# A change to a kernel

A Trainium2 kernel in raw Bass. Each change is traced through the code before it is run; then its result is given, and at the end why.

## The inputs

From the reference program:

~~~python
kernel_name = 'mk_flamingo_gated_d1_seqx_r8_f94d82'
~~~

The reference program's inputs, by name, type and shape:

~~~text
x: float32 [64, 128, 128]
ctx_1024: float32 [64, 77, 128]
g_xattn: float32 [1]
g_ffn: float32 [1]
L0_xattn_Wk: float32 [128, 128]
L0_xattn_Wq: float32 [128, 128]
L0_xattn_Wv: float32 [128, 128]
L0_ffn_sim_matrix: float32 [128, 16]
L0_ffn_gates: float32 [16]
L0_ffn_q_proj: float32 [16, 128, 128]
L0_ffn_k_proj: float32 [16, 128, 128]
L0_ffn_v_proj: float32 [16, 128, 128]
L0_ffn_o_proj: float32 [16, 128, 128]
~~~

## The kernel

This version passes the check below. Parts that the changes do not touch are left out, as marked.

~~~python
from contextlib import ExitStack
import concourse.bass as bass
from concourse import mybir
ALU = mybir.AluOpType
ACT = mybir.ActivationFunctionType
F32 = mybir.dt.float32
F16 = mybir.dt.float16
U32 = mybir.dt.uint32
I32 = mybir.dt.int32
AX_X = mybir.AxisListType.X
P = 128
G = 4
Q, K, V, O = range(4)
EPS = 1e-5
X_UP = 4096.0
W_UP = 16384.0
W_SLOTS = 4
F_SLOTS = 4
Z_SLOTS = 8
G_SLOTS = 3
LEAD = 4
O_READY = 7
Y_FIRST = 8
GATE_STEPS = 12
EXP_AT = 8
QUAD = 4
PAIRS_Y = 8
def flamingo_gated_moe_attention(nc, x, ctx_in, g_xattn, g_ffn, Wk, Wq, Wv, sim_matrix, gates,
                                 q_proj, k_proj, v_proj, o_proj, out):
    B, T, C = x.shape
    _, S, _ = ctx_in.shape
    E = sim_matrix.shape[1]
    assert T == P and C == P and E == 16 and B % G == 0
    NG = B // G
    N = G * P
    X_LOADS = [0, G, 2 * G, B // 4, B // 2, 3 * B // 4, B]
    RSQRT_C = float(P) ** -0.5
    PAIRS = E // 2
    with ExitStack() as ctx:
        def sb(name, shape, dt=F32):
            return ctx.enter_context(nc.sbuf_tensor(name, shape, dt))
        def psum(name):
            return ctx.enter_context(nc.psum_tensor(name, [P, N], F32))
        def sem(name):
            return ctx.enter_context(nc.semaphore(name))
        x_all = sb("x_all", [P, B, C])
# ... lines 47 to 117 left out
        w_out = sb("w_out", [P, 2, E, G])
        wT = sb("wT", [E * G, P])
        w_rows = nc.dram_tensor("w_rows", [NG, E * G, P], F32, kind="Internal").ap()
# ... lines 121 to 123 left out
        v_sb = sb("v_sb", [P, G, P])
# ... lines 125 to 128 left out
        rs_d = sb("rs_d", [P, G])
        pcT = sb("pcT", [P, N])
        oT = sb("oT", [P, 2, 2, N], F16)
        y_end = sb("y_end", [P, 4, QUAD, P])
        acc = [psum("acc_q"), psum("acc_k"), psum("acc_v")]
        y0 = psum("y0")
        x2T_p = psum("x2T_p")
        oT_p = psum("oT_p")
        m0 = psum("m0")
        m1 = psum("m1")
# ... lines 139 to 175 left out
        x1_done = sem("x1_done")
# ... lines 177 to 202 left out
        v_tok_sb = sem("v_tok_sb")
# ... lines 204 to 208 left out
        cpT_sb = sem("cpT_sb")
        oT_ps = sem("oT_ps")
        oT_hi_done = sem("oT_hi_done")
        oT_lo_done = sem("oT_lo_done")
        w_out_done = sem("w_out_done")
        y_ps = sem("y_ps")
        y_added = sem("y_added")
        y_end_ps = sem("y_end_ps")
        y_end_scaled = sem("y_end_scaled")
        y_end_added = sem("y_end_added")
        block = ctx.enter_context(nc.Block())
        def wait(eng, s, count):
            if count > 0:
                eng.wait_ge(s, count)
        def cap(groups):
            return min(groups, NG)
        def has(g):
            return 0 <= g < NG
        def passes(eng, body):
            for i in range(-2, NG + 2):
                body(i)
        def zq_at(i, s):
            g, e = (i, s + LEAD) if s < E - LEAD else (i + 1, s - E + LEAD)
            return [(g, e)] if has(g) else []
        Y_BANKS = (y0, oT_p)
        END_Y_BANKS = ((acc[Q], acc[K]), (acc[V], x2T_p))
        END_BANKS = ((y0, oT_p, m0, m1), (acc[Q], acc[K], acc[V], x2T_p))
        def end_fill(g, p):
            return g == NG - 2 and p >= PAIRS_Y // 2
        def y_at(i, s):
            if s % 2 == 1 or i >= NG:
                return []
            g, p = (i - 1, (s - Y_FIRST) // 2) if s >= Y_FIRST else (i - 2, (s + E - Y_FIRST) // 2)
            return [(g, p)] if has(g) else []
        def y_banks(g, p):
            return END_Y_BANKS[p % 2] if end_fill(g, p) else Y_BANKS
        def wait_zq_low(eng, g, e):
            wait(eng, zq_lo_pool, E * g + e + 1)
        def wait_used(eng, g, e, used, last):
            if e == E - 1:
                wait(eng, last, g + 1)
            else:
                wait(eng, used, (E - 1) * g + e + 1)
        def before(g, e, slots):
            return (g, e - slots) if e >= slots else (g - 1, E + e - slots)
        def rows(t, g, b):
            return t[:, bass.ds(G * g + b, 1), :].rearrange("p a c -> p (a c)")
        def tok(b):
            return slice(b * P, (b + 1) * P)
        HIGH_AT = [(-1, 2), (-1, 4), (-1, 8), (0, 1)]
        LOW_AT = [(-1, 7), (-1, 9), (-1, 10), (0, 3)]
        @block.sync
        def _(sp):
            x_v = x.rearrange("b n c -> n b c")
            c_v = ctx_in.rearrange("b s c -> s b c")
            o_v = out.rearrange("b n c -> n b c")
            def load_x(c):
                seqs = slice(X_LOADS[c], X_LOADS[c + 1])
                sp.dma_start(x_all[:, seqs, :], x_v[:, seqs, :]).then_inc(x_in[c], 16)
            load_x(0)
            sp.dma_start(ctx_g[:], c_v[:, 0:G, :]).then_inc(ctx_loaded, 16)
            sp.dma_start(wq_sb[:], Wq).then_inc(kq_in, 16)
            sp.dma_start(wk_sb[:], Wk).then_inc(kq_in, 16)
            for m, w in enumerate((q_proj, k_proj, v_proj, o_proj)):
                sp.dma_start(stage[:, m], w.rearrange("e c h -> c e h")).then_inc(proj_in[m], 16)
                if m == 0:
                    load_x(1)
            for c in range(2, len(X_LOADS) - 1):
                load_x(c)
            def load_context(g):
                sp.wait_ge(ctxT_ps, g)
                sp.dma_start(ctx_g[:], c_v[:, bass.ds(G * g, G), :]).then_inc(ctx_loaded, 16)
            def weight_rows(g):
                wait(sp, wT_sb, g + 1)
                sp.dma_start(w_rows[bass.ds(g, 1)].rearrange("a r n -> (a r) n"), wT[:]).then_inc(w_rows_in, 16)
                wait(sp, w_rows_in, 16 * g + 16)
            def spread(g, j, ring, done, full_done):
                wait(sp, full_done, E * g + 2 * (j - W_SLOTS + 1))
                src = w_rows[bass.ds(g, 1), 2 * G * j:2 * G * (j + 1), :].rearrange("a r n -> (a r n)")
                sp.dma_start(ring[:, j % W_SLOTS].rearrange("p e n -> p (e n)"),
                             src.partition_broadcast(P)).then_inc(done[j % W_SLOTS], 16)
            def spread_q(g, j):
                if has(g):
                    spread(g, j, wq_bc, wq_in, zq_full_done)
            def store(g):
                if g < NG - 1:
                    wait(sp, y_added, 8 * PAIRS_Y * (g + 1))
                else:
                    wait(sp, y_added, 8 * PAIRS_Y * g + 4 * PAIRS_Y)
                    wait(sp, y_end_added, 4 * PAIRS_Y)
                sp.dma_start(o_v[:, bass.ds(G * g, G), :], x_all[:, bass.ds(G * g, G), :]).then_inc(out_stored, 16)
            def body(i):
                g1, g2, gc, gd = i + 2, i + 1, i - 1, i - 2
                for s in range(E):
                    if s in (2, 4):
                        spread_q(i, PAIRS - 2 + s // 4)
                    if s == 7 and has(g1 + 1):
                        load_context(g1 + 1)
                    if s == 9 and has(g2):
                        weight_rows(g2)
                        for j in range(3):
                            spread_q(g2, j)
                    if s == 12:
                        spread_q(g2, 3)
                    if s == 8 and has(gd):
                        store(gd)
                    if s == 14:
                        spread_q(g2, 4)
                    if s == 15:
                        spread_q(g2, 5)
            passes(sp, body)
            sp.wait_ge(out_stored, 16 * NG)
        @block.gpsimd
        def _(pool):
            nc.gpsimd.memset(ident[:], 0.0).then_inc(pool_set, 1)
            nc.gpsimd.memset(ones[:], 1.0)
            nc.gpsimd.memset(w_new[:], 0.0)
            nc.gpsimd.memset(minus_half[:], -0.5)
            nc.gpsimd.memset(plus_half[:], 0.5)
            nc.gpsimd.iota(iota_i[:], pattern=[[1, E]], base=0, channel_multiplier=0).then_inc(pool_set, 1)
            pool.wait_ge(pool_set, 2)
            nc.gpsimd.affine_select(out=ident[:], in_=ident[:], compare_op=ALU.not_equal, fill=1.0, base=0,
                                    pattern=[[-1, P]], channel_multiplier=1).then_inc(consts, 1)
            def setup_norms():
                pool.wait_ge(prep_dve, 3)
                nc.gpsimd.tensor_tensor(sim_nrm[:], sim_sq[:], plus_half[:], ALU.pow).then_inc(nrm_root, 1)
            def first_rstd(g):
                wait(pool, bn1_done, 2 * g + 2)
                wait(pool, xn_done, g)
                nc.gpsimd.tensor_scalar(shift1[:], mv1[:, :, 0], -1.0, None, ALU.mult)
                nc.gpsimd.tensor_scalar(rstd1[:], mv1[:, :, 1], EPS, None, ALU.add).then_inc(rstd1_step, 1)
                wait(pool, rstd1_step, 3 * g + 1)
                nc.gpsimd.tensor_tensor(rstd1[:], rstd1[:], minus_half[:], ALU.pow).then_inc(rstd1_step, 1)
                wait(pool, rstd1_step, 3 * g + 2)
                nc.gpsimd.tensor_tensor(shift1[:], shift1[:], rstd1[:], ALU.mult).then_inc(rstd1_step, 1)
            def second_rstd(g):
                wait(pool, bn2_done, 2 * g + 2)
                wait(pool, x2_done, g)
                nc.gpsimd.tensor_scalar(shift2[:], mv2[:, :, 0], -1.0, None, ALU.mult)
                nc.gpsimd.tensor_scalar(rstd2[:], mv2[:, :, 1], EPS, None, ALU.add).then_inc(rstd2_step, 1)
                wait(pool, rstd2_step, 3 * g + 1)
                nc.gpsimd.tensor_tensor(rstd2[:], rstd2[:], minus_half[:], ALU.pow).then_inc(rstd2_step, 1)
                wait(pool, rstd2_step, 3 * g + 2)
                nc.gpsimd.tensor_tensor(shift2[:], shift2[:], rstd2[:], ALU.mult).then_inc(rstd2_step, 1)
            def second_norm(g):
                wait(pool, rnorm_done, g)
                nc.gpsimd.tensor_scalar(norm2[:], mv2[:, :, 1], float(C), None, ALU.mult).then_inc(norm_step, 1)
                wait(pool, norm_step, 3 * g + 1)
                nc.gpsimd.tensor_tensor(norm2[:], norm2[:], plus_half[:, 0:G], ALU.pow).then_inc(norm_step, 1)
                wait(pool, norm_step, 3 * g + 2)
                nc.gpsimd.tensor_tensor(norm2[:], norm2[:], rstd2[:], ALU.mult).then_inc(norm_step, 1)
            def zq_low(g, e):
                wait(pool, zq_hi_done, E * g + e + 1)
                nc.gpsimd.tensor_tensor(zq[:, 1, e % Z_SLOTS, :], zq_full[:, e % F_SLOTS, :],
                                        zq[:, 0, e % Z_SLOTS, :], ALU.subtract).then_inc(zq_lo_pool, 1)
            def y_end_add(k):
                g = NG - 1
                for j in range(QUAD):
                    for b in range(2):
                        n = 2 * (QUAD * k + j) + b
                        wait(pool, y_end_scaled, 2 * k + b + 1)
                        wait(pool, y_end_added, n - 1)
                        nc.gpsimd.tensor_tensor(rows(x_all, g, 2 + b), y_end[:, 2 * (k % 2) + b, j, :],
                                                rows(x_all, g, 2 + b), ALU.add).then_inc(y_end_added, 1)
            def body(i):
                g1, g2 = i + 2, i + 1
                if i == -2:
                    first_rstd(0)
                    setup_norms()
                for s in range(E):
                    if s == 0 and has(g2):
                        second_rstd(g2)
                    for g, e in zq_at(i, s):
                        zq_low(g, e)
                    if s == 1 and has(g2):
                        second_norm(g2)
                    if s == 11 and has(g1 + 1):
                        first_rstd(g1 + 1)
                    if i == NG and s >= E - QUAD:
                        y_end_add(s - E + QUAD)
            passes(pool, body)
        @block.scalar
        def _(act):
# ... lines 392 to 402 left out
            act.wait_ge(prep_pe, 2)
            nc.scalar.activation(m_kq[:], acc[Q][:, 0:P], ACT.Copy).then_inc(m_kq_done, 1)
            nc.scalar.activation(wvT[:], acc[K][:, 0:P], ACT.Copy, scale=tanh_x[:]).then_inc(wvT_done, 1)
            def weight_high(m):
                act.wait_ge(prep_dve, 5)
                nc.scalar.activation(w_hi[:, m], stage[:, m], ACT.Copy, scale=w_up[:, m:m + 1]).then_inc(hi_done, 1)
            def zq_high(g, e):
                wait(act, zq_full_done, E * g + e + 1)
                wait_used(act, *before(g, e, Z_SLOTS), zq_used, acc_ps[V])
                nc.scalar.activation(zq[:, 0, e % Z_SLOTS, :], zq_full[:, e % F_SLOTS, :],
                                     ACT.Copy).then_inc(zq_hi_done, 1)
            def y_end_scale(k):
                g = NG - 1
                wait(act, w_out_done, 2 * g + 2)
                for b in range(2):
                    wait(act, y_end_ps, QUAD * k + 2 + b + 1)
                    wait(act, y_end_added, 2 * QUAD * (k - 2) + 2 * QUAD)
                    for j in range(QUAD):
                        e = QUAD * k + j
                        last = nc.scalar.activation(y_end[:, 2 * (k % 2) + b, j, :],
                                                    END_BANKS[k % 2][2 + b][:, tok(j)], ACT.Copy,
                                                    scale=w_out[:, g % 2, e, 2 + b:3 + b])
                    last.then_inc(y_end_scaled, 1)
            def body(i):
                g1, g2, gc, gd = i + 2, i + 1, i - 1, i - 2
                for s in range(E):
                    if s == E - 1 and has(i):
                        wait(act, cscore_ps, i)
                        wait(act, v_tok_ps, i)
                        for m, dst in enumerate((qT, kT, vT)):
                            wait(act, acc_ps[m], i + 1)
                            nc.scalar.activation(dst[:], acc[m][:], ACT.Copy,
                                                 scale=1.0 / (X_UP * W_UP)).then_inc(acc_sb[m], 1)
                    for g, e in zq_at(i, s):
                        zq_high(g, e)
                    if s == 0 and has(gc):
                        wait(act, v_tok_ps, gc + 1)
                        wait(act, oT_ps, gc)
                        nc.scalar.activation(v_sb[:].rearrange("p b h -> p (b h)"), m0[:],
                                             ACT.Copy).then_inc(v_tok_sb, 1)
                    if s == 1 and has(g2):
                        wait(act, rstd2_step, 3 * g2 + 3)
# ... lines 445 to 506 left out
                    if s == 10 and has(g1):
                        wait(act, vx_ps, g1 + 1)
                        wait(act, att_ps, g1)
                        nc.scalar.activation(vx[:], m0[0:S, :], ACT.Copy).then_inc(vx_sb, 1)
                    if s == 11 and has(g2):
                        wait(act, x2T_sb, g2 + 1)
                        wait(act, zq_full_done, E * g2)
                        nc.scalar.activation(x2T_p[:], x2T[:], ACT.Copy).then_inc(x2T_moved, 1)
                    if s == 12 and has(g1):
                        wait(act, pxT_ps, g1 + 1)
                        wait(act, att_ps, g1)
                        nc.scalar.activation(pxT[:], m1[0:S, :], ACT.Copy).then_inc(pxT_sb, 1)
                    if (i, s) in HIGH_AT:
                        weight_high(HIGH_AT.index((i, s)))
                    if i == NG and s >= E - QUAD:
                        y_end_scale(s - E + QUAD)
            passes(act, body)
        @block.vector
        def _(dve):
            def stats(g, src, bn, mv, done):
                for b in range(G):
                    last = nc.vector.bn_stats(bn[:, b, :], rows(src, g, b))
                last.then_inc(done, 1)
                wait(dve, done, 2 * g + 1)
                for b in range(G):
                    last = nc.vector.bn_aggr(mv[:, b, :], bn[:, b, :])
                last.then_inc(done, 1)
            def setup():
                dve.wait_ge(small_in, 16 * 5)
                nc.vector.tensor_tensor(sim_sq[:], sim_sb[:], sim_sb[:], ALU.mult).then_inc(prep_dve, 1)
                dve.wait_ge(consts, 1)
                nc.vector.tensor_copy(iota_f[:], iota_i[:]).then_inc(prep_dve, 1)
                dve.wait_ge(prep_pe, 3)
                nc.vector.tensor_copy(sim_sq[:], acc[V][:, 0:E]).then_inc(prep_dve, 1)
            def weight_max(m):
                dve.wait_ge(proj_in[m], 16)
                nc.vector.tensor_reduce(wmax[:, m:m + 1], stage[:, m].rearrange("p e h -> p (e h)"), AX_X,
                                        ALU.max, apply_absolute_value=True).then_inc(wmax_done, 1)
            def setup_weights():
                dve.wait_ge(nrm_root, 1)
                step = prep_chain
                nc.vector.tensor_scalar(sim_nrm[:], sim_nrm[:], 1e-12, None, ALU.max).then_inc(step, 1)
                dve.wait_ge(step, 1)
                nc.vector.reciprocal(sim_nrm[:], sim_nrm[:]).then_inc(step, 1)
                dve.wait_ge(step, 2)
                nc.vector.tensor_tensor(sn[:], sim_sb[:], sim_nrm[:], ALU.mult).then_inc(prep_dve, 1)
                dve.wait_ge(wmax_ps, 1)
                nc.vector.tensor_reduce(wmax_t[:], acc[V][0:4, 0:P], AX_X, ALU.max).then_inc(step, 1)
                dve.wait_ge(step, 3)
                nc.vector.tensor_scalar(wmax_d[:], ident[0:4, 0:4], wmax_t[:], None, ALU.mult).then_inc(step, 1)
                dve.wait_ge(wmax_ps, 2)
                nc.vector.tensor_scalar(wmax_all[:], acc[K][:, 0:4], 2.0 ** -60, 2.0 ** 60, ALU.max,
                                        ALU.min).then_inc(step, 1)
                dve.wait_ge(step, 5)
                nc.vector.tensor_scalar(w_pow[:].bitcast(U32), wmax_all[:].bitcast(U32), 0x7F800000, None,
                                        ALU.bitwise_and).then_inc(step, 1)
                dve.wait_ge(step, 6)
                nc.vector.reciprocal(w_up[:], w_pow[:]).then_inc(step, 1)
                nc.vector.tensor_scalar(score_scale[:], w_pow[:, Q:Q + 1], w_pow[:, K:K + 1], RSQRT_C,
                                        ALU.mult, ALU.mult)
                nc.vector.tensor_scalar(out_scale[:], w_pow[:, V:V + 1], w_pow[:, O:O + 1], 1.0 / W_UP,
                                        ALU.mult, ALU.mult).then_inc(step, 1)
                dve.wait_ge(step, 8)
                nc.vector.tensor_scalar(w_up[:], w_up[:], W_UP, None, ALU.mult).then_inc(prep_dve, 1)
                dve.wait_ge(tanh_done, 1)
                nc.vector.tensor_scalar(out_scale[:], out_scale[:], tanh_f[:], None, ALU.mult).then_inc(prep_dve, 1)
            def weight_low(m):
                dve.wait_ge(hi_done, m + 1)
                nc.vector.scalar_tensor_tensor(
                    out=w_lo[:, m].rearrange("p e h -> p (e h)"), in0=stage[:, m].rearrange("p e h -> p (e h)"),
                    scalar=w_up[:, m:m + 1], in1=w_hi[:, m].rearrange("p e h -> p (e h)"),
                    op0=ALU.mult, op1=ALU.subtract).then_inc(lo_done, 1)
            def gate_logits(g):
                def link(ins, n):
                    ins.then_inc(gate_step, 1)
                    dve.wait_ge(gate_step, GATE_STEPS * g + n)
# ... lines 583 to 594 left out
                def link(ins, n):
                    ins.then_inc(gate_step, 1)
                    dve.wait_ge(gate_step, GATE_STEPS * g + n)
# ... lines 598 to 615 left out
            def gate_softmax(g):
                def link(ins, n):
                    ins.then_inc(gate_step, 1)
                    dve.wait_ge(gate_step, GATE_STEPS * g + n)
                wait(dve, gate_exp, g + 1)
                link(nc.vector.tensor_tensor(mask[:], gate_e[:], mask[:], ALU.mult), EXP_AT + 1)
                link(nc.vector.reduce_sum(wsum[:], mask[:], AX_X), EXP_AT + 2)
                link(nc.vector.reciprocal(wsum[:], wsum[:]), EXP_AT + 3)
                wait(dve, w_out_done, 2 * (g - G_SLOTS) + 2)
                nc.vector.tensor_tensor(w_new[:, g % G_SLOTS, 0].rearrange("p e b -> p b e"), mask[:],
                                        wsum[:].unsqueeze(2).broadcast_to([P, G, E]), ALU.mult).then_inc(w_ready, 1)
                dve.sem_inc(gate_step, 1)
            def zq_scale(g, e):
                if e == 0:
                    wait(dve, x2T_moved, g + 1)
                if e % 2 == 0:
                    j = e // 2
                    wait(dve, wq_in[j % W_SLOTS], 16 * (PAIRS // W_SLOTS * g + j // W_SLOTS + 1))
                wait_zq_low(dve, *before(g, e, F_SLOTS))
                nc.vector.tensor_tensor(zq_full[:, e % F_SLOTS, :], wq_bc[:, e // 2 % W_SLOTS, e % 2], x2T_p[:],
                                        ALU.mult).then_inc(zq_full_done, 1)
            def out_weights(g):
                wait(dve, rsum_c_done, g + 1)
                nc.vector.tensor_scalar(rs_d[:], rsum_c[:], out_scale[:], None, ALU.mult).then_inc(w_out_done, 1)
                wait(dve, w_out_done, 2 * g + 1)
                wait(dve, y_added, 8 * PAIRS_Y * (g - 1))
                nc.vector.tensor_tensor(w_out[:, g % 2], w_new[:, g % G_SLOTS, 0],
                                        rs_d[:].unsqueeze(1).broadcast_to([P, E, G]), ALU.mult).then_inc(w_out_done, 1)
            def oT_low(g):
                wait(dve, oT_hi_done, g + 1)
                nc.vector.tensor_tensor(oT[:, g % 2, 1, :], oT_p[:], oT[:, g % 2, 0, :],
                                        ALU.subtract).then_inc(oT_lo_done, 1)
            def y_add(g, k, seqs, banks, first):
                for j in range(QUAD):
                    for b, bank in zip(seqs, banks):
                        e = QUAD * k + j
                        wait(dve, y_added, first - 1)
                        nc.vector.scalar_tensor_tensor(
                            out=rows(x_all, g, b), in0=bank[:, tok(j)], scalar=w_out[:, g % 2, e, b:b + 1],
                            in1=rows(x_all, g, b), op0=ALU.mult, op1=ALU.add).then_inc(y_added, 1)
                        first += 1
            def y_pair_add(g, p):
                wait(dve, w_out_done, 2 * g + 2)
                wait(dve, y_ps, PAIRS_Y * g + p + 1)
                seqs = (0, 1) if p % 2 == 0 else (2, 3)
                y_add(g, p // 2, seqs, y_banks(g, p), 8 * (PAIRS_Y * g + p))
            def y_end_add(k):
                g = NG - 1
                wait(dve, w_out_done, 2 * g + 2)
                wait(dve, y_end_ps, QUAD * k + 2)
                y_add(g, k, (0, 1), END_BANKS[k % 2], 8 * (PAIRS_Y * g + k))
            def first_stats(g):
                dve.wait_ge(x_in[max(c for c, first in enumerate(X_LOADS) if first <= g * G)], 16)
                wait(dve, rstd1_step, 3 * g)
                stats(g, x_all, bn1, mv1, bn1_done)
            def body(i):
# ... lines 672 to 677 left out
                for s in range(E):
                    for g, e in zq_at(i, s):
                        zq_scale(g, e)
                    if s == 1 and has(gc):
                        wait(dve, cscore_ps, gc + 1)
                        wait(dve, cexp_done, gc)
                        nc.vector.tensor_reduce(nmax_c[:], m1[:].rearrange("p (b t) -> p b t", b=G), AX_X,
                                                ALU.max, negate=True).then_inc(cmax_done, 1)
                        wait(dve, cmax_done, 2 * gc + 1)
                        nc.vector.tensor_scalar(nmax_c[:], nmax_c[:], score_scale[:], None,
                                                ALU.mult).then_inc(cmax_done, 1)
                    if s == 3 and has(gc):
                        wait(dve, cexp_done, gc + 1)
                        nc.vector.reciprocal(rsum_c[:], sum_c[:]).then_inc(rsum_c_done, 1)
                    if s == 3 and has(g2):
                        wait(dve, norm_step, 3 * g2 + 3)
                        nc.vector.tensor_scalar(rnorm2[:], norm2[:], 1e-12, X_UP, ALU.max,
                                                ALU.mult).then_inc(rnorm_done, 1)
                        wait(dve, rnorm_done, g2 + 1)
                        nc.vector.reciprocal(rnorm2[:], rnorm2[:]).then_inc(rnorm_inv, 1)
# ... lines 698 to 703 left out
                    if s == 9 and has(g1):
                        wait(dve, xscore_ps, g1 + 1)
                        wait(dve, xexp_done, g1)
                        nc.vector.tensor_reduce(nmax_x[:], m1[:, 0:G * S].rearrange("p (b t) -> p b t", b=G),
                                                AX_X, ALU.max, negate=True).then_inc(xmax_done, 1)
                    if s == 9 and first:
                        weight_max(K)
# ... lines 711 to 718 left out
                        out_weights(gc)
                    if s == Y_FIRST and has(gc):
                        oT_low(gc)
                    for g, p in y_at(i, s - 1):
                        y_pair_add(g, p)
                    if i == NG and s in (1, 2, 8, 9):
                        y_pair_add(gd, PAIRS_Y // 2 + (1, 2, 8, 9).index(s))
                    if i == NG and s == 10:
                        out_weights(gc)
                    if i == NG and s >= E - QUAD:
                        y_end_add(s - E + QUAD)
                    if s == 14 and has(g1):
                        wait(dve, att_ps, g1 + 1)
                        wait(dve, rsum_x_done, g1 + 1)
                        for b in range(G):
                            last = nc.vector.scalar_tensor_tensor(
                                out=rows(x_all, g1, b), in0=m1[:, tok(b)], scalar=rsum_x[:, b:b + 1],
                                in1=rows(x_all, g1, b), op0=ALU.mult, op1=ALU.add)
                        last.then_inc(x1_done, 1)
                    if s == 15 and has(g1):
                        wait(dve, x1_done, g1 + 1)
                        wait(dve, rstd2_step, 3 * g1)
                        wait(dve, norm_step, 3 * g1)
# ... lines 742 to 744 left out
                        setup_weights()
                    if (i, s) in LOW_AT:
                        weight_low(LOW_AT.index((i, s)))
            passes(dve, body)
        @block.tensor
        def _(pe):
            pe.wait_ge(kq_in, 16 * 2)
            nc.tensor.matmul(acc[Q][:, 0:P], wk_sb[:], wq_sb[:], start=True, stop=True).then_inc(prep_pe, 1)
            pe.wait_ge(consts, 1)
            pe.wait_ge(small_in, 16 * 5)
            nc.tensor.transpose(acc[K][:, 0:P], wv_sb[:], ident[:]).then_inc(prep_pe, 1)
            pe.wait_ge(prep_dve, 1)
            nc.tensor.matmul(acc[V][:, 0:E], ones[:], sim_sq[:], start=True, stop=True).then_inc(prep_pe, 1)
            def share_weight_max():
                pe.wait_ge(wmax_done, 4)
                pe.wait_ge(prep_dve, 3)
                nc.tensor.transpose(acc[V][0:4, 0:P], wmax[:], ident[:]).then_inc(wmax_ps, 1)
                pe.wait_ge(prep_chain, 4)
                pe.wait_ge(wvT_done, 1)
                nc.tensor.matmul(acc[K][:, 0:4], ones[0:4, :], wmax_d[:], start=True, stop=True).then_inc(wmax_ps, 1)
            def experts(i, s):
                if i == 0 and s == 0:
# ... lines 767 to 780 left out
                if s < E - 1:
                    last.then_inc(zq_used, 1)
            def y_chunk(g, k, b, bank):
                for n, (half, w) in enumerate(((0, w_hi), (0, w_lo), (1, w_hi))):
                    last = nc.tensor.matmul(bank[:], oT[:, g % 2, half, tok(b)],
                                            w[:, O, QUAD * k:QUAD * (k + 1), :].rearrange("p e c -> p (e c)"),
                                            start=(n == 0), stop=(n == 2))
                return last
            def y_pair(g, p):
                if p == 0:
                    if g == 0:
                        pe.wait_ge(lo_done, 4)
                    pe.wait_ge(oT_hi_done, g + 1)
                    pe.wait_ge(oT_lo_done, g + 1)
                done = 8 * (PAIRS_Y * g + p)
                if not end_fill(g, p):
                    wait(pe, y_added, done)
                elif p < PAIRS_Y // 2 + 2:
                    for m in ((Q, K), (V,))[p % 2]:
                        wait(pe, acc_sb[m], NG)
                    wait(pe, zq_full_done, E * NG)
                else:
                    wait(pe, y_added, done - 8)
                for b, bank in zip((0, 1) if p % 2 == 0 else (2, 3), y_banks(g, p)):
                    last = y_chunk(g, p // 2, b, bank)
                last.then_inc(y_ps, 1)
            def y_end(k):
                g = NG - 1
                if k == 0:
                    wait(pe, oT_hi_done, NG)
                    wait(pe, oT_lo_done, NG)
                    wait(pe, y_added, 8 * (PAIRS_Y * g - PAIRS_Y // 2))
                elif k == 1:
                    wait(pe, y_added, 8 * PAIRS_Y * g)
                else:
                    wait(pe, y_added, 8 * (PAIRS_Y * g + k - 1))
                    wait(pe, y_end_scaled, 2 * (k - 1))
                for b in range(G):
                    y_chunk(g, k, b, END_BANKS[k % 2][b]).then_inc(y_end_ps, 1)
            SMALL_AT = [(Q, 1), (K, 0), (K, 2), (V, 1)]
            def small_product(i, s, b):
                g1, g2 = i + 2, i + 1
                if s == 4 and has(g2):
                    if b == 0:
                        if i == -1:
                            pe.wait_ge(prep_dve, 4)
                        wait(pe, x2T_sb, g2 + 1)
                    last = nc.tensor.matmul(m0[:, b * E:(b + 1) * E], x2T[:, tok(b)], sn[:],
                                            start=True, stop=True)
                    if b == G - 1:
                        last.then_inc(logit_ps, 1)
                if s == 9 and has(g1):
                    if b == 0:
                        wait(pe, xnT_sb, g1 + 1)
                        wait(pe, kxT_sb, g1 + 1)
                    last = nc.tensor.matmul(m1[:, b * S:(b + 1) * S], xnT[:, tok(b)],
                                            kxT[:, b * S:(b + 1) * S], start=True, stop=True)
                    if b == G - 1:
                        last.then_inc(xscore_ps, 1)
            def scores(g, i):
                wait(pe, acc_sb[K], g + 1)
                wait(pe, x1_done, cap(i + 2))
                for b in range(G):
                    done = nc.tensor.matmul(m1[:, tok(b)], qT[:, tok(b)], kT[:, tok(b)], start=True, stop=True)
                done.then_inc(cscore_ps, 1)
            def body(i):
# ... lines 847 to 849 left out
                for s in range(E):
# ... lines 851 to 868 left out
                    if s == 2 and has(g2):
                        wait(pe, x2_done, g2 + 1)
                        wait(pe, v_tok_sb, cap(i))
                        for b in range(G):
                            last = nc.tensor.transpose(m0[:, tok(b)], x2[:, b, :], ident[:])
# ... lines 874 to 882 left out
                        for b in range(G):
                            last = nc.tensor.transpose(m0[:, tok(b)], xn[:, b, :], ident[:])
                        last.then_inc(xnT_ps, 1)
                    if s == O_READY and has(gc):
                        wait(pe, v_tok_sb, gc + 1)
                        wait(pe, cpT_sb, gc + 1)
                        wait(pe, y_added, 8 * (PAIRS_Y * gc - (PAIRS_Y // 2 if end else 0)))
                        for b in range(G):
                            last = nc.tensor.matmul(oT_p[:, tok(b)], v_sb[:, b, :], pcT[:, tok(b)],
                                                    start=True, stop=True)
                        last.then_inc(oT_ps, 1)
                    if end and s in (8, 9):
                        y_pair(gd, PAIRS_Y - 10 + s)
                    if end and s >= E - QUAD:
                        y_end(s - E + QUAD)
                    if s == 6 and has(g1):
                        wait(pe, ctx_loaded, 16 * g1 + 16)
                        wait(pe, cpT_sb, cap(i))
                        wait(pe, x1_done, cap(i + 2))
                        for b in range(G):
                            last = nc.tensor.transpose(m1[:, b * S:(b + 1) * S], ctx_g[:, b, :],
                                                       ident[0:S, 0:S])
                        last.then_inc(ctxT_ps, 1)
                    if s == 7 and has(g1):
                        if i == -2:
                            pe.wait_ge(m_kq_done, 1)
                        wait(pe, ctxT_sb, g1 + 1)
                        nc.tensor.matmul(m1[:, 0:G * S], m_kq[:], ctxT[:], start=True, stop=True).then_inc(kxT_ps, 1)
                    if s == 8 and has(g2):
                        wait(pe, w_ready, g2 + 1)
                        wait(pe, xnT_sb, cap(i + 3))
                        nc.tensor.transpose(m0[:, 0:P], w_new[:, g2 % G_SLOTS].rearrange("p h e b -> p (h e b)"),
# ... lines 915 to 939 left out
_INS = ['x', 'ctx_1024', 'g_xattn', 'g_ffn', 'L0_xattn_Wk', 'L0_xattn_Wq', 'L0_xattn_Wv', 'L0_ffn_sim_matrix',
        'L0_ffn_gates', 'L0_ffn_q_proj', 'L0_ffn_k_proj', 'L0_ffn_v_proj', 'L0_ffn_o_proj']
def kernel(**inputs):
# ... lines 943 to 948 left out
    for name in _INS:
        a = _np.ascontiguousarray(inputs[name])
        arrays[f"in_{name}_dram"] = a
        args.append(nc.dram_tensor(f"in_{name}_dram", a.shape, _mybir.dt.from_np(a.dtype), kind="ExternalInput").ap())
    out = nc.dram_tensor("out_dram", arrays["in_x_dram"].shape, _mybir.dt.float32, kind="ExternalOutput").ap()
# ... lines 954 to 957 left out
~~~

## The check

Each version is built for the chip and then run in the instruction-level simulator with its race detector on. The run must end, and the outputs must be finite and agree with the reference within bounds. A version can fail by a data race, a semaphore race, a deadlock, NaN or inf, wrong values, a read of memory that it has not written, or a refusal by the build. The simulator fills memory that was never written with NaN and refuses most reads of bytes that still belong to an earlier tile. The race detector takes semaphore waits and drains, with what follows from them, as order. Queue order serves between TensorE's matmuls and transposes, except in the row-tile case below; on another engine it does not order a compute instruction's write after an earlier compute instruction's read, whatever the distance. It also counts as data races, when nothing orders them, two engines on one PSUM bank and 32-partition quadrant, reads included; two matmuls from different row tiles of one tiling mode into one bank and quadrant; and two Pool instructions in which different Q7 cores both read or both write the same 16 partitions, the cores being counted from each operand's start partition. A wait on an engine's compute instruction covers its earlier compute instructions. Most reads of SBUF or PSUM bytes last written under another tensor's name are refused, padding included.

## Change 1, to the kernel above

~~~diff
--- before.py
+++ after.py
@@ -25,6 +25,11 @@
 EXP_AT = 8
 QUAD = 4
 PAIRS_Y = 8
+Y_PAIRS = ((0, 0, True), (0, 2, True), (1, 0, True), (1, 2, False),
+           (2, 0, True), (2, 2, True), (3, 0, True), (3, 2, False))
+Y_PAIRS_LAST = ((0, 0, True), (0, 2, False), (1, 0, True), (1, 2, False),
+                (2, 0, True), (3, 0, True), (2, 2, True), (3, 2, True))
+ADDS = 2 * QUAD
 def flamingo_gated_moe_attention(nc, x, ctx_in, g_xattn, g_ffn, Wk, Wq, Wv, sim_matrix, gates,
                                  q_proj, k_proj, v_proj, o_proj, out):
     B, T, C = x.shape
@@ -129,7 +134,7 @@
         rs_d = sb("rs_d", [P, G])
         pcT = sb("pcT", [P, N])
         oT = sb("oT", [P, 2, 2, N], F16)
-        y_end = sb("y_end", [P, 4, QUAD, P])
+        y_sc = sb("y_sc", [P, 2, 2, QUAD, P])
         acc = [psum("acc_q"), psum("acc_k"), psum("acc_v")]
         y0 = psum("y0")
         x2T_p = psum("x2T_p")
@@ -213,9 +218,8 @@
         w_out_done = sem("w_out_done")
         y_ps = sem("y_ps")
         y_added = sem("y_added")
-        y_end_ps = sem("y_end_ps")
-        y_end_scaled = sem("y_end_scaled")
-        y_end_added = sem("y_end_added")
+        y_scaled = sem("y_scaled")
+        y_pool_added = sem("y_pool_added")
         block = ctx.enter_context(nc.Block())
         def wait(eng, s, count):
             if count > 0:
@@ -230,18 +234,40 @@
         def zq_at(i, s):
             g, e = (i, s + LEAD) if s < E - LEAD else (i + 1, s - E + LEAD)
             return [(g, e)] if has(g) else []
-        Y_BANKS = (y0, oT_p)
-        END_Y_BANKS = ((acc[Q], acc[K]), (acc[V], x2T_p))
-        END_BANKS = ((y0, oT_p, m0, m1), (acc[Q], acc[K], acc[V], x2T_p))
+        END_Y_BANKS = ((y0, oT_p), (m0, m1), (acc[Q], acc[K]), (acc[V], x2T_p))
         def end_fill(g, p):
             return g == NG - 2 and p >= PAIRS_Y // 2
+        def y_banks(g, p):
+            if g == NG - 1:
+                return END_Y_BANKS[p % 4]
+            return END_Y_BANKS[2 + p % 2] if end_fill(g, p) else END_Y_BANKS[0]
+        def y_pairs(g):
+            return Y_PAIRS_LAST if g == NG - 1 else Y_PAIRS
         def y_at(i, s):
             if s % 2 == 1 or i >= NG:
                 return []
             g, p = (i - 1, (s - Y_FIRST) // 2) if s >= Y_FIRST else (i - 2, (s + E - Y_FIRST) // 2)
             return [(g, p)] if has(g) else []
-        def y_banks(g, p):
-            return END_Y_BANKS[p % 2] if end_fill(g, p) else Y_BANKS
+        def on_dve(g, p):
+            return y_pairs(g)[p][2]
+        def dve_pairs(g, p):
+            return 6 * g + sum(pair[2] for pair in y_pairs(g)[:p])
+        def pool_pairs(g, p):
+            return 2 * g + sum(not pair[2] for pair in y_pairs(g)[:p])
+        def wait_y_read(eng, g, p):
+            if on_dve(g, p):
+                wait(eng, y_added, ADDS * (dve_pairs(g, p) + 1))
+            else:
+                wait(eng, y_scaled, pool_pairs(g, p) + 1)
+        def wait_y_summed(eng, g, p):
+            b = y_pairs(g)[p][1]
+            same = [n for n in range(p) if y_pairs(g)[n][1] == b]
+            if not same:
+                wait(eng, x1_done, g + 1)
+            elif on_dve(g, same[-1]):
+                wait(eng, y_added, ADDS * (dve_pairs(g, same[-1]) + 1))
+            else:
+                wait(eng, y_pool_added, ADDS * (pool_pairs(g, same[-1]) + 1))
         def wait_zq_low(eng, g, e):
             wait(eng, zq_lo_pool, E * g + e + 1)
         def wait_used(eng, g, e, used, last):
@@ -291,11 +317,8 @@
                 if has(g):
                     spread(g, j, wq_bc, wq_in, zq_full_done)
             def store(g):
-                if g < NG - 1:
-                    wait(sp, y_added, 8 * PAIRS_Y * (g + 1))
-                else:
-                    wait(sp, y_added, 8 * PAIRS_Y * g + 4 * PAIRS_Y)
-                    wait(sp, y_end_added, 4 * PAIRS_Y)
+                wait(sp, y_added, ADDS * 6 * (g + 1))
+                wait(sp, y_pool_added, ADDS * 2 * (g + 1))
                 sp.dma_start(o_v[:, bass.ds(G * g, G), :], x_all[:, bass.ds(G * g, G), :]).then_inc(out_stored, 16)
             def body(i):
                 g1, g2, gc, gd = i + 2, i + 1, i - 1, i - 2
@@ -310,7 +333,7 @@
                             spread_q(g2, j)
                     if s == 12:
                         spread_q(g2, 3)
-                    if s == 8 and has(gd):
+                    if s == 11 and has(gd):
                         store(gd)
                     if s == 14:
                         spread_q(g2, 4)
@@ -361,31 +384,37 @@
                 wait(pool, zq_hi_done, E * g + e + 1)
                 nc.gpsimd.tensor_tensor(zq[:, 1, e % Z_SLOTS, :], zq_full[:, e % F_SLOTS, :],
                                         zq[:, 0, e % Z_SLOTS, :], ALU.subtract).then_inc(zq_lo_pool, 1)
-            def y_end_add(k):
-                g = NG - 1
+            def y_pool_add(g, p):
+                k, b0, _ = y_pairs(g)[p]
+                n = pool_pairs(g, p)
+                wait(pool, y_scaled, n + 1)
+                wait_y_summed(pool, g, p)
                 for j in range(QUAD):
                     for b in range(2):
-                        n = 2 * (QUAD * k + j) + b
-                        wait(pool, y_end_scaled, 2 * k + b + 1)
-                        wait(pool, y_end_added, n - 1)
-                        nc.gpsimd.tensor_tensor(rows(x_all, g, 2 + b), y_end[:, 2 * (k % 2) + b, j, :],
-                                                rows(x_all, g, 2 + b), ALU.add).then_inc(y_end_added, 1)
+                        wait(pool, y_pool_added, ADDS * n + 2 * j + b - 1)
+                        nc.gpsimd.tensor_tensor(rows(x_all, g, b0 + b), y_sc[:, n % 2, b, j, :],
+                                                rows(x_all, g, b0 + b), ALU.add).then_inc(y_pool_added, 1)
             def body(i):
-                g1, g2 = i + 2, i + 1
+                g1, g2, gc, gd = i + 2, i + 1, i - 1, i - 2
                 if i == -2:
                     first_rstd(0)
                     setup_norms()
                 for s in range(E):
                     if s == 0 and has(g2):
                         second_rstd(g2)
+                    if s == 0 and has(gd) and i <= NG:
+                        y_pool_add(gd, 3)
                     for g, e in zq_at(i, s):
                         zq_low(g, e)
                     if s == 1 and has(g2):
                         second_norm(g2)
                     if s == 11 and has(g1 + 1):
                         first_rstd(g1 + 1)
-                    if i == NG and s >= E - QUAD:
-                        y_end_add(s - E + QUAD)
+                    if s == 8 and has(gd) and i <= NG:
+                        y_pool_add(gd, 7)
+                    if i == NG and s == 12:
+                        y_pool_add(gc, 1)
+                        y_pool_add(gc, 3)
             passes(pool, body)
         @block.scalar
         def _(act):
@@ -411,18 +440,18 @@
                 wait_used(act, *before(g, e, Z_SLOTS), zq_used, acc_ps[V])
                 nc.scalar.activation(zq[:, 0, e % Z_SLOTS, :], zq_full[:, e % F_SLOTS, :],
                                      ACT.Copy).then_inc(zq_hi_done, 1)
-            def y_end_scale(k):
-                g = NG - 1
+            def y_scale(g, p):
+                k, b0, _ = y_pairs(g)[p]
+                n = pool_pairs(g, p)
                 wait(act, w_out_done, 2 * g + 2)
-                for b in range(2):
-                    wait(act, y_end_ps, QUAD * k + 2 + b + 1)
-                    wait(act, y_end_added, 2 * QUAD * (k - 2) + 2 * QUAD)
+                wait(act, y_ps, PAIRS_Y * g + p + 1)
+                wait(act, y_pool_added, ADDS * (n - 1))
+                for b, bank in enumerate(y_banks(g, p)):
                     for j in range(QUAD):
                         e = QUAD * k + j
-                        last = nc.scalar.activation(y_end[:, 2 * (k % 2) + b, j, :],
-                                                    END_BANKS[k % 2][2 + b][:, tok(j)], ACT.Copy,
-                                                    scale=w_out[:, g % 2, e, 2 + b:3 + b])
-                    last.then_inc(y_end_scaled, 1)
+                        last = nc.scalar.activation(y_sc[:, n % 2, b, j, :], bank[:, tok(j)], ACT.Copy,
+                                                    scale=w_out[:, g % 2, e, b0 + b:b0 + b + 1])
+                last.then_inc(y_scaled, 1)
             def body(i):
                 g1, g2, gc, gd = i + 2, i + 1, i - 1, i - 2
                 for s in range(E):
@@ -518,8 +547,15 @@
                         nc.scalar.activation(pxT[:], m1[0:S, :], ACT.Copy).then_inc(pxT_sb, 1)
                     if (i, s) in HIGH_AT:
                         weight_high(HIGH_AT.index((i, s)))
-                    if i == NG and s >= E - QUAD:
-                        y_end_scale(s - E + QUAD)
+                    if s == 14 and has(gc) and i < NG:
+                        y_scale(gc, 3)
+                    if s == 6 and has(gd) and i < NG:
+                        y_scale(gd, 7)
+                    if i == NG and s == 9:
+                        y_scale(gd, 7)
+                    if i == NG and s == 12:
+                        y_scale(gc, 1)
+                        y_scale(gc, 3)
             passes(act, body)
         @block.vector
         def _(dve):
@@ -638,32 +674,29 @@
                 wait(dve, rsum_c_done, g + 1)
                 nc.vector.tensor_scalar(rs_d[:], rsum_c[:], out_scale[:], None, ALU.mult).then_inc(w_out_done, 1)
                 wait(dve, w_out_done, 2 * g + 1)
-                wait(dve, y_added, 8 * PAIRS_Y * (g - 1))
+                wait(dve, y_added, ADDS * 6 * (g - 1))
+                wait(dve, y_scaled, 2 * (g - 1))
                 nc.vector.tensor_tensor(w_out[:, g % 2], w_new[:, g % G_SLOTS, 0],
                                         rs_d[:].unsqueeze(1).broadcast_to([P, E, G]), ALU.mult).then_inc(w_out_done, 1)
             def oT_low(g):
                 wait(dve, oT_hi_done, g + 1)
                 nc.vector.tensor_tensor(oT[:, g % 2, 1, :], oT_p[:], oT[:, g % 2, 0, :],
                                         ALU.subtract).then_inc(oT_lo_done, 1)
-            def y_add(g, k, seqs, banks, first):
-                for j in range(QUAD):
-                    for b, bank in zip(seqs, banks):
-                        e = QUAD * k + j
-                        wait(dve, y_added, first - 1)
-                        nc.vector.scalar_tensor_tensor(
-                            out=rows(x_all, g, b), in0=bank[:, tok(j)], scalar=w_out[:, g % 2, e, b:b + 1],
-                            in1=rows(x_all, g, b), op0=ALU.mult, op1=ALU.add).then_inc(y_added, 1)
-                        first += 1
-            def y_pair_add(g, p):
+            def y_add(g, p):
+                k, b0, _ = y_pairs(g)[p]
+                n = ADDS * dve_pairs(g, p)
                 wait(dve, w_out_done, 2 * g + 2)
                 wait(dve, y_ps, PAIRS_Y * g + p + 1)
-                seqs = (0, 1) if p % 2 == 0 else (2, 3)
-                y_add(g, p // 2, seqs, y_banks(g, p), 8 * (PAIRS_Y * g + p))
-            def y_end_add(k):
-                g = NG - 1
-                wait(dve, w_out_done, 2 * g + 2)
-                wait(dve, y_end_ps, QUAD * k + 2)
-                y_add(g, k, (0, 1), END_BANKS[k % 2], 8 * (PAIRS_Y * g + k))
+                wait_y_summed(dve, g, p)
+                for j in range(QUAD):
+                    for b, bank in enumerate(y_banks(g, p)):
+                        e = QUAD * k + j
+                        wait(dve, y_added, n - 1)
+                        nc.vector.scalar_tensor_tensor(
+                            out=rows(x_all, g, b0 + b), in0=bank[:, tok(j)],
+                            scalar=w_out[:, g % 2, e, b0 + b:b0 + b + 1], in1=rows(x_all, g, b0 + b),
+                            op0=ALU.mult, op1=ALU.add).then_inc(y_added, 1)
+                        n += 1
             def first_stats(g):
                 dve.wait_ge(x_in[max(c for c, first in enumerate(X_LOADS) if first <= g * G)], 16)
                 wait(dve, rstd1_step, 3 * g)
@@ -678,6 +711,9 @@
                 for s in range(E):
                     for g, e in zq_at(i, s):
                         zq_scale(g, e)
+                    for g, p in y_at(i, s - 1):
+                        if on_dve(g, p):
+                            y_add(g, p)
                     if s == 1 and has(gc):
                         wait(dve, cscore_ps, gc + 1)
                         wait(dve, cexp_done, gc)
@@ -719,14 +755,6 @@
                         out_weights(gc)
                     if s == Y_FIRST and has(gc):
                         oT_low(gc)
-                    for g, p in y_at(i, s - 1):
-                        y_pair_add(g, p)
-                    if i == NG and s in (1, 2, 8, 9):
-                        y_pair_add(gd, PAIRS_Y // 2 + (1, 2, 8, 9).index(s))
-                    if i == NG and s == 10:
-                        out_weights(gc)
-                    if i == NG and s >= E - QUAD:
-                        y_end_add(s - E + QUAD)
                     if s == 14 and has(g1):
                         wait(dve, att_ps, g1 + 1)
                         wait(dve, rsum_x_done, g1 + 1)
@@ -745,6 +773,15 @@
                         setup_weights()
                     if (i, s) in LOW_AT:
                         weight_low(LOW_AT.index((i, s)))
+                    if i == NG and s == 2:
+                        y_add(gd, 4)
+                    if i == NG and s == 3:
+                        out_weights(gc)
+                        y_add(gd, 5)
+                    if i == NG and s == Y_FIRST:
+                        y_add(gd, 6)
+                        for p in (0, 2, 4, 5, 6, 7):
+                            y_add(gc, p)
             passes(dve, body)
         @block.tensor
         def _(pe):
@@ -792,31 +829,28 @@
                         pe.wait_ge(lo_done, 4)
                     pe.wait_ge(oT_hi_done, g + 1)
                     pe.wait_ge(oT_lo_done, g + 1)
-                done = 8 * (PAIRS_Y * g + p)
-                if not end_fill(g, p):
-                    wait(pe, y_added, done)
-                elif p < PAIRS_Y // 2 + 2:
+                if g == NG - 1:
+                    if p == 0:
+                        wait_y_read(pe, NG - 2, 3)
+                    elif p < 4:
+                        wait_y_read(pe, NG - 2, p + 4)
+                    else:
+                        wait_y_read(pe, g, p - 4)
+                elif not end_fill(g, p):
+                    if p > 0:
+                        wait_y_read(pe, g, p - 1)
+                    elif g > 0:
+                        wait_y_read(pe, g - 1, PAIRS_Y - 1)
+                elif p < 6:
                     for m in ((Q, K), (V,))[p % 2]:
                         wait(pe, acc_sb[m], NG)
                     wait(pe, zq_full_done, E * NG)
                 else:
-                    wait(pe, y_added, done - 8)
-                for b, bank in zip((0, 1) if p % 2 == 0 else (2, 3), y_banks(g, p)):
-                    last = y_chunk(g, p // 2, b, bank)
+                    wait_y_read(pe, g, p - 2)
+                k, b0, _ = y_pairs(g)[p]
+                for b, bank in enumerate(y_banks(g, p)):
+                    last = y_chunk(g, k, b0 + b, bank)
                 last.then_inc(y_ps, 1)
-            def y_end(k):
-                g = NG - 1
-                if k == 0:
-                    wait(pe, oT_hi_done, NG)
-                    wait(pe, oT_lo_done, NG)
-                    wait(pe, y_added, 8 * (PAIRS_Y * g - PAIRS_Y // 2))
-                elif k == 1:
-                    wait(pe, y_added, 8 * PAIRS_Y * g)
-                else:
-                    wait(pe, y_added, 8 * (PAIRS_Y * g + k - 1))
-                    wait(pe, y_end_scaled, 2 * (k - 1))
-                for b in range(G):
-                    y_chunk(g, k, b, END_BANKS[k % 2][b]).then_inc(y_end_ps, 1)
             SMALL_AT = [(Q, 1), (K, 0), (K, 2), (V, 1)]
             def small_product(i, s, b):
                 g1, g2 = i + 2, i + 1
@@ -883,18 +917,6 @@
                         for b in range(G):
                             last = nc.tensor.transpose(m0[:, tok(b)], xn[:, b, :], ident[:])
                         last.then_inc(xnT_ps, 1)
-                    if s == O_READY and has(gc):
-                        wait(pe, v_tok_sb, gc + 1)
-                        wait(pe, cpT_sb, gc + 1)
-                        wait(pe, y_added, 8 * (PAIRS_Y * gc - (PAIRS_Y // 2 if end else 0)))
-                        for b in range(G):
-                            last = nc.tensor.matmul(oT_p[:, tok(b)], v_sb[:, b, :], pcT[:, tok(b)],
-                                                    start=True, stop=True)
-                        last.then_inc(oT_ps, 1)
-                    if end and s in (8, 9):
-                        y_pair(gd, PAIRS_Y - 10 + s)
-                    if end and s >= E - QUAD:
-                        y_end(s - E + QUAD)
                     if s == 6 and has(g1):
                         wait(pe, ctx_loaded, 16 * g1 + 16)
                         wait(pe, cpT_sb, cap(i))
@@ -908,6 +930,20 @@
                             pe.wait_ge(m_kq_done, 1)
                         wait(pe, ctxT_sb, g1 + 1)
                         nc.tensor.matmul(m1[:, 0:G * S], m_kq[:], ctxT[:], start=True, stop=True).then_inc(kxT_ps, 1)
+                    if s == O_READY and has(gc):
+                        wait(pe, v_tok_sb, gc + 1)
+                        wait(pe, cpT_sb, gc + 1)
+                        if gc > 0:
+                            wait_y_read(pe, gd, 3 if end else PAIRS_Y - 1)
+                        for b in range(G):
+                            last = nc.tensor.matmul(oT_p[:, tok(b)], v_sb[:, b, :], pcT[:, tok(b)],
+                                                    start=True, stop=True)
+                        last.then_inc(oT_ps, 1)
+                    if end and s in (8, 9):
+                        y_pair(gd, PAIRS_Y - 10 + s)
+                    if end and s == 12:
+                        for p in range(PAIRS_Y):
+                            y_pair(gc, p)
                     if s == 8 and has(g2):
                         wait(pe, w_ready, g2 + 1)
                         wait(pe, xnT_sb, cap(i + 3))
~~~

### Trace

**Step 1. Hunks in order.**
- Constants: tables `Y_PAIRS`, `Y_PAIRS_LAST`, and `ADDS = 8`.
- SBUF: `y_end` [P,4,4,P] becomes `y_sc` [P,2,2,4,P].
- Semaphores: three `y_end_*` go; `y_scaled` and `y_pool_added` come.
- Helpers: `END_Y_BANKS` has four bank pairs; `dve_pairs`, `pool_pairs`, `wait_y_read`, `wait_y_summed` are new.
- Sync: `store` takes two counts and moves from s=8 to s=11.
- Pool: `y_pool_add`, at s=0 (p3) and s=8 (p7), and for the last group at i=NG, s=12.
- Scalar: `y_scale`, at s=14, s=6, and at i=NG s=9 and s=12.
- Vector: new waits in `out_weights`, `y_add` replaces two functions, y adds move early in the step, new end schedule.
- TensorE: `y_pair` waits rewritten, `y_end` removed, `O_READY` block moved behind the s=6 and s=7 blocks.

**Step 2. Do the pair tables cover the work and match the constants?** `Y_PAIRS` holds every (k, b0) with k in 0..3 and b0 in {0,2}; False at p=3 and p=7, so 6 and 2. `Y_PAIRS_LAST` holds the same eight, False at p=1 and p=3, again 6 and 2. `6 * g` and `2 * g` are therefore right in both. `store` waits 48(g+1) and 16(g+1), the complete totals. `y_sc` is 2·2·4·128·4 = 8192 B, as was `y_end` (4·4·128·4).

**Step 3. Are increments in count order?** Vector for g<NG-1 runs p=0,1,2 at s=9,11,13, then p=4,5,6 at s=1,3,5 of the next trip; p=3 and p=7 are skipped by `on_dve`. At i=NG it runs gd's 4,5,6 at s=2,3,8, then gc's 0,2,4,5,6,7. `dve_pairs(g,6)` = 6g+5, agreeing. Scalar runs p3, p7, and at the end 1, 3; Pool likewise. Each semaphore has one incrementing engine, and targets are cumulative. No semaphore race appears.

**Step 4. Are the row sums ordered across engines?** Rows 2,3 of a normal group: p1 (Vector), p3 (Pool), p5 (Vector), p7 (Pool). `wait_y_summed(pool, g, 3)` waits `y_added` ≥ 8(6g+2), which completes p1. Vector p5 waits `y_pool_added` ≥ 8(2g+1), completing p3. Pool p7 finds `same[-1]` = 5 and waits 8(6g+5), since `dve_pairs(g,5)` = 6g+4. Rows 0,1 stay on Vector: p0, p2, p4, p6. Last group rows 2,3: Pool p1, p3, then Vector p6 waits 8(2g+2), then p7. Inside one pair, `wait(dve, y_added, n - 1)` finishes add n-2, the previous one on that row; Pool's `ADDS * n + 2 * j + b - 1` does the same. Consecutive pairs on one row are joined by full-pair waits. The Trainium skill's GPSIMD page warns that consecutive Pool instructions are not ordered between cores; here both operands start at partition 0 over 128 partitions, and the count is waited.

**Step 5. Can Pool's first write to the last group's rows race an earlier reader?** The p1 add waits `x1_done` and `y_scaled`. Scalar's `y_scale` waited `y_ps`, and TensorE had waited `x2_done` before transposing x2. Vector's bn reads are covered by `bn2_done`, waited by Pool in `second_rstd`. Closed.

**Step 6. `y_sc` slots.** n%2 selects a slot. At g=1, p3: n=2, waits `y_pool_added` ≥ 8, which is Pool's use n=0 finished. p7: n=3 waits 16, use n=1 finished. At the end n=2g waits 8(2g-1), n=2g+1 waits 16g. Only the last of eight activations increments, and a wait on it covers the earlier ones. Pool waits `y_scaled` ≥ n+1 before reading. The activation reads fp32 PSUM with a [P,1] scale and writes SBUF, while Pool touches only SBUF: legal.

**Step 7. Reuse of `y0`, `oT_p`.** p4 waits `wait_y_read(g,3)`: `y_scaled` ≥ 2g+1. p0 of the next group waits 2g+2 via p7, and `O_READY` waits the same p7 before writing `oT_p`. At the end, `O_READY` needs only gd's p3, since p4..p7 use other banks. The last group's p0 also waits `oT_hi_done` and `oT_lo_done`. No two engines meet on a bank.

**Step 8. The end banks.** For NG-2: p4 (acc Q,K) and p5 (acc V, x2T_p) wait `acc_sb` and `zq_full_done`; p6 and p7 wait p4 and p5 read. Last group: p1 takes `m0`, `m1`. Does waiting on NG-2's p5 cover readers of these? The closing lines are `wait(pe, v_tok_sb, gc + 1)` and `wait(pe, cpT_sb, gc + 1)` at `O_READY`, earlier on the same queue. p2 waits NG-2's p6, p3 waits NG-2's p7 on Scalar, p4..p7 wait p0..p3. All match `p % 4`.

**Step 9. `w_out`.** `w_out[g%2]` was read for g-2 by Vector and Scalar. `y_added` ≥ 48(g-1) and `y_scaled` ≥ 2(g-1) cover both. At i=NG the call moves from s=10 to s=3, after the reciprocal printed above it in that step; `rs_d`'s earlier reader is covered by the `w_out_done` wait of a prior `y_add`. Closed.

**Step 10. Deadlock in a middle trip.** Chain: Scalar p3 at s=14 needs TensorE p3 (s=14), which needs Vector p2 (s=13), which needs TensorE p2 (s=12). Next trip: TensorE p4 (s=0), Vector p4 (s=1), TensorE p5 (s=2), Vector p5 (s=3) needing Pool p3 (s=0). Pool's preceding `second_rstd` needs Vector's stats from s=15 earlier. Then TensorE p6 (s=4), Vector p6 (s=5), TensorE p7 (s=6), Scalar p7 (s=6), `O_READY` (s=7), Pool p7 (s=8), store (s=11). Every edge goes back or stays within a step in order. The store stalls only Sync, ahead of spreads for the next group. The TensorE placement by `y_at` is in left-out lines.

**Step 11. Deadlock at i=NG.** Vector parks at s=8 on the last group's pairs, after `oT_low(gc)` and gd's p6. TensorE reaches s=12 needing gd's p3..p7 reads and `oT_lo_done`, all earlier. gd's p7 is scaled at Scalar s=9 and added by Pool at its s=8 slot. Scalar's `y_scale(gc,3)` waits 16g, which is that Pool add. TensorE p5 waits Scalar p1, p7 waits Scalar p3; Vector p6 waits Pool p3. No cycle.

**Step 12. `O_READY` now follows `wait(pe, ctxT_sb, g1 + 1)`.** A cycle would need the engine making `ctxT` to wait on `oT_ps` first. Those lines are left out. `ctxT_ps` is signalled at s=6, a step before, so nothing printed makes that cycle.

**Step 13. Weighing.** Counts, banks, slots and row orders close. The riskiest new access is Pool's add into rows shared with Vector's sums, closed by `wait_y_summed` in both directions. The remaining risk is the moved `O_READY` block against unseen Scalar order. The forecast is a pass.

Verdict before the run: it passes the check (chance of passing: 85 in 100).

### Result

The version passed the check.

## Why change 1 passed

A near version failed with a data race:

~~~text
RaceCondition: Single-core race (core 0)
READ(x_all) without proper synchronization with prior op WRITE(x_all) which is Pool instruction #700, but this READ is only synchronized with Pool instructions through #699.
Prior Instruction I-1890 :  PL TensorTensor wait:S[y_pool_added]>=253 out=[dt.float32@x_all_set+7936:[[8192, 128], [1, 128]]] in=[dt.float32@y_sc_set+1408:[[2048, 128], [1, 128]], dt.float32@x_all_set+7936:[[8192, 128], [1, 128]]] op=AluOpType.add  update:S[y_pool_added]++1
[cut]
~~~

From that version to this one:

~~~diff
--- before.py
+++ after.py
@@ -403,5 +403,5 @@
                     if s == 0 and has(g2):
                         second_rstd(g2)
-                    if s == 0 and has(gd):
+                    if s == 0 and has(gd) and i <= NG:
                         y_pool_add(gd, 3)
                     for g, e in zq_at(i, s):
@@ -411,5 +411,5 @@
                     if s == 11 and has(g1 + 1):
                         first_rstd(g1 + 1)
-                    if s == 8 and has(gd):
+                    if s == 8 and has(gd) and i <= NG:
                         y_pool_add(gd, 7)
                     if i == NG and s == 12:
~~~

`passes` runs `range(-2, NG + 2)`, so trip NG+1 exists, and there `gd` is NG-1. The last group has its own schedule: Pool already ran `y_pool_add(gc, 1)` and `y_pool_add(gc, 3)` at i=NG, s=12. The guards `i <= NG` stop trip NG+1 from entering the ordinary slots for that group.

The near version lacked them. The message's wait 253 is 8·31+6-1, so n=31, j=3, b=0, group 15, NG=16. The offsets agree: 7936 = 62·128, row 62 = 4·15+2; 1408 = 1024+3·128. Increment 255 belongs to #700. The next add waits 254, which covers only #699. The repeated pair's first add waits 247 (its row wait 248), so its read of row 62 has no wait covering #700. The reader is cut; this repeated Pool add is the likely one. The deciding rule is the checker's: a read needs a wait or an explicit drain covering the earlier write.

The repeat would also add pair 3 twice. The second guard stops `y_pool_add(gd, 7)`, with n=32, from waiting for `y_scaled` ≥ 33 when Scalar makes only 32 increments: a hang by the code, not run.

The trace in hindsight. The forecast was right. Steps 3, 4 and 6 decided it: increments in count order, `wait_y_summed` both ways, `y_sc` slots. The gap is trip NG+1: no step runs it or names `i <= NG`. Step 3's "Pool likewise" and step 11's "No cycle." both depend on that guard. Step 13 ranks the shared rows as riskiest, but the near failure came from repeating a finished pair. Steps 10 and 12 leaned on left-out TensorE and `ctxT` lines; the pass settles both doubts for the simulated run, not for a chip.

To carry over. When the last group gets its own schedule, run every remaining trip of the loop through each ordinary slot and check that, on every engine, a guard keeps the group out of each slot whose work its own schedule has already done.
